# A change to a kernel

A Trainium2 kernel in raw Bass. Each change is traced through the code before it is run; then its result is given, and at the end why.

## The inputs

From the reference program:

~~~python
kernel_name = 'mk_sandwich_d1_jaxref_r4_adb6c4'
~~~

The reference program's inputs, by name, type and shape:

~~~text
L0_attn_hidden_states: float32 [4, 1024, 256]
L0_attn_attention_mask: float32 [4, 256]
L0_attn_rel_embeddings: float32 [128, 256]
L0_attn_Wq: float32 [256, 256]
L0_attn_bq: float32 [256]
L0_attn_Wk: float32 [256, 256]
L0_attn_bk: float32 [256]
L0_attn_Wv: float32 [256, 256]
L0_attn_bv: float32 [256]
L0_attn_Wo: float32 [256, 256]
L0_attn_bo: float32 [256]
L0_attn_ln_scale: float32 [256]
L0_attn_ln_bias: float32 [256]
L0_ffn_W1: float32 [8, 256, 1024]
L0_ffn_b1: float32 [8, 1024]
L0_ffn_W2: float32 [8, 1024, 256]
L0_ffn_b2: float32 [8, 256]
L0_ffn_Wr: float32 [256, 8]
L0_ffn_br: float32 [8]
~~~

## The kernel

This version passes the check below. Parts that the changes do not touch are left out, as marked.

~~~python
from contextlib import ExitStack
import numpy as np
import concourse.bass as bass
from concourse import mybir
from concourse.alu_op_type import AluOpType as ALU
F32 = mybir.dt.float32
BF16 = mybir.dt.bfloat16
I32 = mybir.dt.int32
U32 = mybir.dt.uint32
ACT = mybir.ActivationFunctionType
AX = mybir.AxisListType
P = 128
B, S, D = 4, 1024, 256
TOK = B * S
NT = TOK // P
H, DH = 16, 16
N = B * H
QT = S // P
# ... lines 19 to 23 left out
ET = NT + E - 1
W3 = 3 * P
BAND = 2 * P - 1
# ... lines 27 to 43 left out
def constants():
# ... lines 45 to 52 left out
    for v in range(BAND):
        for tab, r, table in ((0, P - 1 - v, c2p), (1, v - (P - 1), p2c)):
            pick[tab, table(r), v] += 1
            pick[tab, right, v] -= 1
    pick[:, left, BAND] += 1
    pick[:, right, BAND] -= 1
# ... lines 59 to 67 left out
    side = np.zeros((P, 2, 8), np.float32)
    side[np.arange(P), :, np.arange(P) // DH] = 1.0
    steps = np.zeros((P, ET + 8 + P + NT), np.float32)
    steps[:, :ET + 8 + P] = np.concatenate([np.arange(ET), np.arange(8), np.arange(P)])
    steps[:, ET + 8 + P:] = np.arange(NT)[None, :] * P + np.arange(P)[:, None] + 1
# ... lines 73 to 75 left out
    return dict(c_pick=pick, c_masks=masks, c_fold=fold, c_side=side, c_steps=steps, c_sel=sel)
def build(nc, x, Wq, bq, Wk, bk, Wv, bv, Wo, bo, rel_emb, ln_s, ln_b, W1, b1, W2, b2, Wr, br,
          c_pick, c_masks, c_fold, c_side, c_steps, c_sel, out):
    ctx = ExitStack()
    with ctx:
        sem = Rack(lambda name: ctx.enter_context(nc.semaphore(name)))
        def dram(name, shape, dt=F32):
            return nc.dram_tensor(name, shape, dt)
        xn_d = dram("xn_d", [TOK, D])
        split_d = dram("split_d", [2, TERMS, N * DH, S], BF16)
        far_d = dram("far_d", [2, N, 2, PARTS, S], BF16)
# ... lines 87 to 90 left out
        ctx_d = dram("ctx_d", [N, P, 2 * P])
        share_d = dram("share_d", [N, S])
# ... lines 93 to 130 left out
def spread(nc, sem, Wk, bk, rel_emb, c_pick, c_masks, c_side, pick_d, posT_d):
    with ExitStack() as ctx:
        def sb(name, shape, dt=F32):
            return ctx.enter_context(nc.sbuf_tensor("s_" + name, shape, dt))
# ... lines 135 to 140 left out
        side = sb("side", [P, 2, 8])
# ... lines 142 to 155 left out
        def _(sp):
            loads = [(wk[:, :, :], Wk.rearrange("(k p) n -> p k n", p=P)),
                     (bk_row[:, :], bk.rearrange("(a n) -> a n", a=1)),
                     (pick[:, 0, :], c_pick[0, :, :]), (pick[:, 1, :], c_pick[1, :, :]),
                     (masks[:, :, :], c_masks), (side[:, :, :], c_side), (rel[:, :], rel_emb)]
# ... lines 161 to 165 left out
            for tab in range(2):
                for n, (first, step, many) in enumerate((KSLOTS, QSLOTS)[tab]):
                    for slot in range(first, first + step * many, step):
# ... lines 169 to 208 left out
        def _(dve):
            dve.wait_ge(loaded, 16 * 7)
            dve.wait_ge(act_made, 3)
            for c in range(2):
                for s in range(2):
                    last = nc.vector.tensor_scalar(far_w[:, c, :, s], side[:, 0, :], posT[:, c, s:s + 1], None, ALU.mult)
# ... lines 215 to 219 left out
def project(nc, sem, spent, x, Wq, bq, Wk, bk, Wv, bv, bo, c_masks, posT_d, xn_d, split_d, far_d, v_d):
# ... lines 221 to 224 left out
    with ExitStack() as ctx:
        def sb(name, shape, dt=F32):
            return ctx.enter_context(nc.sbuf_tensor("p_" + name, shape, dt))
# ... lines 228 to 266 left out
        def _(sp):
# ... lines 268 to 290 left out
            for s in range(-2, NG + 1):
# ... lines 292 to 299 left out
                if live(g):
                    b, half = g // 2, g % 2
                    sp.wait_ge(lo_made, g + 1)
                    for m in range(4):
                        for n, (first, step, many) in enumerate((QSLOTS, KSLOTS)[m // 2]):
                            at = ((m // 2 * TERMS + first) * (N * DH) + b * D + m % 2 * P) * S + half * G
                            sp.dma_start(view(split_d, at, [[S, P], [step * N * DH * S, many], [1, G]]),
                                         part[g % 2][:, n, m, :].unsqueeze(1).to_broadcast([P, many, G])
                                         ).then_inc(split_out[g % 2], 16)
                    sp.wait_ge(far_lo_made, g + 1)
                    for m in range(4):
                        at = (m // 2 * N + b * H + m % 2 * 8) * 2 * PARTS * S + half * G
# ... lines 312 to 324 left out
        def _(dve):
# ... lines 326 to 328 left out
            for s in range(-3, NG + 1):
# ... lines 330 to 362 left out
                if live(g):
# ... lines 364 to 369 left out
                    nc.vector.tensor_tensor(v32[g % 2][:, :, 0:H * VDIM].rearrange("p t (h e) -> p t h e", e=VDIM)[:, :, :, 0:DH],
                                            v_ps[:, :, :].rearrange("p t (h e) -> p t h e", e=DH),
                                            bv_b[:, :].rearrange("p (h e) -> p h e", e=DH).unsqueeze(1).to_broadcast([P, GT, H, DH]),
# ... lines 373 to 405 left out
                    keep_qk(g, 0)
                if live(back):
                    act.wait_ge(far_made, back + 1)
                    if back >= 2:
                        act.wait_ge(far_out[back % 2], 16 * 4 * (back // 2))
                    nc.scalar.copy(far_part[back % 2][:, 0, :], far_ps[:, :]).then_inc(far_hi_made, 1)
                if live(g):
                    keep_qk(g, 1)
                if live(ahead):
                    normal(ahead, 0)
                    normal(ahead, 1)
                if live(g):
                    keep_qk(g, 2)
                if live(back):
                    act.wait_ge(rest_made, back + 1)
                    nc.scalar.copy(part[back % 2][:, 1, :, :], rest[:, :, :]).then_inc(mid_made, 1)
                if live(g):
                    keep_qk(g, 3)
                if live(ahead):
                    normal(ahead, 2)
                    normal(ahead, 3)
                if live(back):
                    act.wait_ge(far_rest_made, back + 1)
                    nc.scalar.copy(far_part[back % 2][:, 1, :], far_rest[:, :]).then_inc(far_mid_made, 1)
                if live(s + 1):
                    act.wait_ge(x_turned, s + 2)
                    if s + 1 >= 2:
                        act.wait_ge(v_made, s)
                    nc.scalar.copy(xT[(s + 1) % 2][:, :, :], xT_ps[:, :, :]).then_inc(xT_made, 1)
                if live(g):
                    act.wait_ge(qk_kept, 4 * g + 4)
                    if g >= 2:
                        act.wait_ge(split_out[g % 2], 16 * 12 * (g // 2))
                    nc.scalar.copy(part[g % 2][:, 0, :, :], qk32[g % 2][:, :, :]).then_inc(hi_made, 1)
        @block.tensor
        def _(pe):
            def turn(g):
                pe.wait_ge(xn_made, GT * (g + 1))
                if g >= 1:
                    pe.wait_ge(xT_made, g)
                for t in range(GT):
                    for k in range(2):
                        last = nc.tensor.transpose(xT_ps[:, k, t * P:(t + 1) * P], xn[g % NB][:, t, k * P:(k + 1) * P],
                                                   masks[:, 4, :])
                last.then_inc(x_turned, 1)
            pe.wait_ge(loaded, 16 * 9)
            turn(0)
            for g in range(NG):
                pe.wait_ge(xT_made, g + 1)
                for m in range(4):
                    w, j = (wq, wk)[m // 2], 4 * g + m
                    if j >= 3:
                        pe.wait_ge(qk_kept, j - 2)
                    for k in range(2):
                        last = nc.tensor.matmul(qk_ps[j % 3][:, :], w[:, k, m % 2 * P:(m % 2 + 1) * P], xT[g % 2][:, k, :],
                                                start=(k == 0), stop=(k == 1))
                    last.then_inc(qk_made, 1)
                if g + 1 < NG:
                    turn(g + 1)
                if g >= 1:
                    pe.wait_ge(v_kept, g)
                for t in range(GT):
                    for k in range(2):
                        last = nc.tensor.matmul(v_ps[:, t, :], xT[g % 2][:, k, t * P:(t + 1) * P], wv[:, k, :],
                                                start=(k == 0), stop=(k == 1))
                last.then_inc(v_made, 1)
                pe.wait_ge(qk_kept, 4 * g + 4)
                if g >= 1:
                    pe.wait_ge(far_rest_made, g)
                for m in range(4):
                    last = nc.tensor.matmul(far_ps[32 * m:32 * m + 32, :], far_w[:, m % 2, :], qk32[g % 2][:, m, :],
                                            start=True, stop=True, skip_group_check=True)
                last.then_inc(far_made, 1)
        @block.gpsimd
        def _(pool):
            pool.wait_ge(loaded, 16 * 9)
            for g in range(NG):
                pool.wait_ge(xn_made, GT * (g + 1))
                if g >= 2:
                    pool.wait_ge(xn_out[g % 2], 16 * (g // 2))
# ... lines 486 to 492 stand in the diff
    FAR = KROWS + PARTS
    BATCH = H
    MROW = XROWS
    ROWS = XROWS + PARTS
    SPOT = 2 * P
    TABLE = QT * SPOT
    PITCH = 2 * TABLE
    PIECES = ((0, 3), (3, QT))
    EDGES = ((0, 3), (3, QT - 1))
    TS = N * QT
    COLUMNS = [([0], [1, 2, 3], [4, 5, 6, 7]), ([0, 1], [2, 3], [4, 5, 6, 7]), ([1, 2], [3, 4], [0], [5, 6, 7]),
               ([2, 3], [4, 5], [0, 1], [6, 7]), ([3, 4], [5, 6], [0, 1, 2], [7]), ([4, 5], [6, 7], [0, 1, 2, 3]),
               ([5, 6], [7], [0], [1, 2, 3, 4]), ([6, 7], [0, 1], [2, 3, 4, 5])]
    with ExitStack() as ctx:
        def sb(name, shape, dt=F32):
            return ctx.enter_context(nc.sbuf_tensor("t_" + name, shape, dt))
        def ps(name, shape):
            return ctx.enter_context(nc.psum_tensor("t_" + name, shape, F32))
        masks = sb("masks", [P, 5, P])
        ident16 = sb("ident16", [P, P], BF16)
        ones, after_rows, before_rows = (sb(w, [9, S], BF16) for w in ("ones", "after_rows", "before_rows"))
        quest, after, before = ([sb(f"{w}{i}", [ROWS, S], BF16) for i in range(BUFS)] for w in ("quest", "after", "before"))
# ... lines 515 to 521 stand in the diff
        top = [sb(f"top{i}", [P, QT]) for i in range(2)]
        top_rest = sb("top_rest", [P, 2, QT])
        top_part = [sb(f"top_part{i}", [P, PARTS, QT], BF16) for i in range(2)]
        topT = [sb(f"topT{i}", [PARTS * QT, P], BF16) for i in range(2)]
        probsT = [sb(f"probsT{i}", [P, S]) for i in range(3)]
        made = [sb(f"made{i}", [P, 2 * P]) for i in range(2)]
        scores_ps = [ps(f"scores{i}", [P, S]) for i in range(2)]
        flip_ps = [ps(f"flip{i}", [P, S // 2]) for i in range(2)]
        table_ps = ps("table_ps", [P, 2, 2 * P])
        sum_ps = ps("sum_ps", [P, 512])
        const_in, rows_in, set_up = sem("t_const_in"), sem("t_rows_in"), sem("t_set_up")
        before_set, ident_made, twin_made = sem("t_before_set"), sem("t_ident_made"), sem("t_twin_made")
        rows_set = [sem(f"t_rows_set{i}") for i in range(BUFS)]
        hats_in = [sem(f"t_hats_in{i}") for i in range(BUFS)]
        top_in = [sem(f"t_top_in{i}") for i in range(BUFS)]
        vals_in = [sem(f"t_vals_in{i}") for i in range(2)]
        skew_out = [[sem(f"t_skew_out{i}{h}") for h in range(2)] for i in range(2)]
        skew_in = [[sem(f"t_skew_in{i}{h}") for h in range(2)] for i in range(2)]
        ctx_out = [sem(f"t_ctx_out{i}") for i in range(2)]
        table_made, table_kept = sem("t_table_made"), sem("t_table_kept")
        side_kept, edge_made, near_made = sem("t_side_kept"), sem("t_edge_made"), sem("t_near_made")
        scored, seen, peaked, leveled = sem("t_scored"), sem("t_seen"), sem("t_peaked"), sem("t_leveled")
        split_made, top_turned, top_kept = sem("t_split_made"), sem("t_top_turned"), sem("t_top_kept")
        flipped, expd, summed, sum_kept = sem("t_flipped"), sem("t_expd"), sem("t_summed"), sem("t_sum_kept")
        def live(s):
            return 0 <= s < TS
        def band_of(t):
            return max(t - 1, 0), min(t + 2, QT)
        block = ctx.enter_context(nc.Block())
        @block.sync
        def _(sp):
            part, far = N * DH * S, PARTS * S
            def load_unit(n):
                i = n % BUFS
                if n >= BUFS:
                    sp.wait_ge(flipped, 2 * QT * (n - BUFS + 1))
                for dst, side_at in ((after[i], TERMS * part), (quest[i], 0)):
                    sp.dma_start(dst[0:KROWS, :], view(split_d, side_at + n * (DH * S), [[part, TERMS], [S, DH], [1, S]])
                                 ).then_inc(hats_in[i], 16)
                for dst, far_at, many in ((quest[i][FAR:FAR + 6, :], n * (2 * far), 2 * PARTS),
                                          (after[i][KROWS:FAR, :], (N + n) * (2 * far) + far, PARTS),
                                          (before[i][KROWS:FAR, :], (N + n) * (2 * far), PARTS)):
                    sp.dma_start(dst, view(far_d, far_at, [[S, many], [1, S]])).then_inc(hats_in[i], 16)
            def load_vals(b):
                if b >= 2:
                    sp.wait_ge(summed, QT * BATCH * (b - 1))
                sp.dma_start(vals[b % 2][:, :, :], view(v_d, b * (S * VROW), [[VROW, P], [P * VROW, QT], [1, VROW]])
                             ).then_inc(vals_in[b % 2], 16)
            def skew_write(n, h):
                sp.wait_ge(table_kept, n * QT + 4 * h + 4)
                if n >= 2:
                    sp.wait_ge(skew_in[n % 2][0], 16 * 2 * (n // 2))
                    sp.wait_ge(skew_in[n % 2][1], 16 * 2 * (n // 2))
                sp.dma_start(view(skew_d, n % 2 * (P * PITCH) + h * 4 * SPOT + 1, [[PITCH, P], [TABLE, 2], [1, 4 * SPOT]]),
                             table[n % 2][:, h, :, :, :].rearrange("p a u v -> p a (u v)")).then_inc(skew_out[n % 2][h], 16)
            def skew_read(n, h):
                if n >= 2:
                    sp.wait_ge(scored, (n - 2) * QT + 4 * h + 4)
                    sp.wait_ge(seen, (n - 2) * QT + 4 * h + 4)
                sp.wait_ge(skew_out[n % 2][h], 16 * (n // 2 + 1))
                lo, hi = PIECES[h]
                for tab in range(2):
                    sp.dma_start(near[n % 2][:, tab, lo:hi, P:W3],
                                 view(skew_d, n % 2 * (P * PITCH) + tab * TABLE + lo * SPOT + P,
                                      [[PITCH - 1, P], [SPOT, hi - lo], [1, SPOT]])).then_inc(skew_in[n % 2][h], 16)
            def store(n):
                sp.wait_ge(sum_kept, n + 1)
                sp.dma_start(view(ctx_d, n * (P * 2 * P), [[2 * P, P], [1, 2 * P]]), made[n % 2][:, :]
                             ).then_inc(ctx_out[n % 2], 16)
            for semaphore in spent:
# ... lines 592 to 615 stand in the diff
        def _(pe):
            ident = masks[:, 4, :]
            def make_table(x):
                n, u = x // QT, x % QT
                i = n % BUFS
                if u == 0:
# ... lines 622 to 628 stand in the diff
                nc.tensor.matmul(table_ps[:, 1, :], after[i][0:KROWS, u * P:(u + 1) * P], rows[:, n % H, 1, :],
                                 start=False, stop=True).then_inc(table_made, 1)
            def score(s):
                n, t = s // QT, s % QT
                i, out = n % BUFS, scores_ps[s % 2]
                if s >= 2:
                    pe.wait_ge(seen, s - 1)
                if s == 0:
                    pe.wait_ge(const_in, 16)
                    pe.wait_ge(ident_made, 1)
                if t == 0 and n < BUFS:
                    pe.wait_ge(rows_set[n], 16 * 3)
                if t == 0:
                    pe.wait_ge(twin_made, n + 1)
                at = 0
                for piece in COLUMNS[t]:
                    size = len(piece) * P
                    keys = after[i] if piece[0] <= t else before[i]
                    nc.tensor.matmul(out[:, at:at + size], quest[i][0:XROWS, t * P:(t + 1) * P],
                                     keys[0:XROWS, piece[0] * P:piece[0] * P + size],
                                     start=at % 512 == 0, stop=(at >= 512 and at + size == S), skip_group_check=True)
                    at += size
                pe.wait_ge(near_made, n * 2 + (1 if t < 3 else 2))
                lo, hi = band_of(t)
                for j in range(lo, hi):
                    last = nc.tensor.matmul(out[:, (j - lo) * P:(j - lo + 1) * P],
                                            near[n % 2][:, 1, j, (t - j + 1) * P:(t - j + 2) * P], ident,
                                            start=False, stop=(j == hi - 1), is_transpose=True, skip_group_check=True)
                last.then_inc(scored, 1)
            def flip(s, half):
                n, j = s // QT, s % QT
                i, out = n % BUFS, flip_ps[half]
                if j == 0 and half == 0:
                    pe.wait_ge(top_in[i], 16 * (n // BUFS + 1))
                if s >= 1:
                    pe.wait_ge(expd, 2 * s - 1 + half)
                lo, hi = 4 * half, 4 * half + 4
                first = True
                for keys, a, z in ((before[i], lo, min(hi, j - 1)), (after[i], max(lo, j + 2), hi)):
                    if z > a:
                        last = nc.tensor.matmul(out[:, (a - lo) * P:(z - lo) * P], keys[:, j * P:(j + 1) * P],
                                                quest[i][:, a * P:z * P], start=first, stop=False, skip_group_check=True)
                        first = False
                ready = n * QT + min(j + 2, QT)
                pe.wait_ge(leveled, ready)
                for t in range(max(lo, j - 1), min(hi, j + 2)):
                    at = (j - band_of(t)[0]) * P
                    last = nc.tensor.matmul(out[:, (t - lo) * P:(t - lo + 1) * P], band[n % 2][:, t, at:at + P], ident,
                                            start=False, stop=True, is_transpose=True, skip_group_check=True)
                last.then_inc(flipped, 1)
            def weigh(s):
                n, j = s // QT, s % QT
                pe.wait_ge(expd, 2 * s + 2)
                b, h = n // BATCH, n % BATCH
                if j == 0:
                    if h == 0:
                        pe.wait_ge(vals_in[b % 2], 16 * (b // 2 + 1))
                    if n >= 1:
                        pe.wait_ge(sum_kept, n)
                for g in range(4):
                    last = nc.tensor.matmul(sum_ps[32 * g:32 * g + 32, 0:2 * P], vals[b % 2][:, j, h * VDIM:h * VDIM + 32],
                                            probsT[s % 3][:, g * 2 * P:(g + 1) * 2 * P],
                                            start=(j == 0), stop=(j == QT - 1), skip_group_check=True)
                last.then_inc(summed, 1)
            def turn_top(n):
                pe.wait_ge(split_made, 5 * (n + 1))
                pe.wait_ge(table_kept, min(n * QT + QT + AHEAD + 2, TS))
                nc.tensor.matmul(table_ps[0:PARTS * QT, 0, 0:P],
                                 top_part[n % 2][:, :, :].rearrange("p a t -> p (a t)"), ident16[:, :],
                                 start=True, stop=True).then_inc(top_turned, 1)
            pe.wait_ge(rows_in, 16)
            for s in range(-AHEAD, TS + LAG + 1):
                back = s - LAG
                if live(back):
                    flip(back, 0)
                if live(s + AHEAD):
                    make_table(s + AHEAD)
                if live(back):
                    flip(back, 1)
                if live(s):
# ... lines 709 to 711 left out
                if s > QT and s % QT == 1 and s // QT <= N:
                    turn_top(s // QT - 1)
        @block.vector
        def _(dve):
            def look(s):
                n, t = s // QT, s % QT
                lo, hi = band_of(t)
                wide, c = (hi - lo) * P, s % 2
                at = (lo - t + 1) * P
# ... lines 721 to 728 left out
                                               accum_out=most[:, c, 0:1]).then_inc(seen, 1)
                dve.wait_ge(seen, s + 1)
                if t == 0 and n >= 2:
                    dve.wait_ge(leveled, (n - 1) * QT)
                    dve.wait_ge(split_made, 5 * (n - 1))
                nc.vector.tensor_scalar(peak[:, c, :], most[:, c, :], 1.0, None, ALU.mult, ALU.max,
                                        accum_out=top[n % 2][:, t:t + 1]).then_inc(peaked, 1)
            def level(s):
                n, t = s // QT, s % QT
                lo, hi = band_of(t)
                wide = (hi - lo) * P
                dve.wait_ge(peaked, s + 1)
                nc.vector.tensor_scalar(band[n % 2][:, t, 0:wide], band[n % 2][:, t, 0:wide], top[n % 2][:, t:t + 1],
                                        None, ALU.subtract).then_inc(leveled, 1)
            nc.vector.memset(ones[:, :], 1.0).then_inc(set_up, 1)
            nc.vector.memset(after_rows[:, :], -1.0).then_inc(set_up, 1)
            dve.wait_ge(set_up, 2)
            nc.vector.memset(after_rows[0:6, :], 1.0).then_inc(set_up, 1)
            dve.wait_ge(set_up, 3)
            nc.vector.memset(after_rows[0:3, :], 0.0).then_inc(set_up, 1)
            dve.wait_ge(const_in, 16)
            nc.vector.tensor_copy(ident16[:, :], masks[:, 4, :]).then_inc(ident_made, 1)
            for s in range(TS):
                look(s)
                if s >= 1:
                    level(s - 1)
            level(TS - 1)
        @block.scalar
        def _(act):
            def keep_table(x):
                n, u = x // QT, x % QT
                h = u // 4
                act.wait_ge(table_made, x + 1)
                if u % 4 == 0 and n >= 2:
                    act.wait_ge(skew_out[n % 2][h], 16 * (n // 2))
                    act.wait_ge(side_kept, (n - 2) * 2 + h + 1)
                nc.scalar.copy(table[n % 2][:, h, :, u % 4, :], table_ps[:, :, :]).then_inc(table_kept, 1)
            def exponent(s, half):
                act.wait_ge(flipped, 2 * s + half + 1)
                if s >= 3 and half == 0:
                    act.wait_ge(summed, s - 2)
                nc.scalar.activation(probsT[s % 3][:, half * 512:(half + 1) * 512], flip_ps[half][:, :], ACT.Exp,
                                     scale=SCALE).then_inc(expd, 1)
            def twin(n):
                i = n % BUFS
                act.wait_ge(hats_in[i], 16 * HATS * (n // BUFS + 1))
                nc.scalar.copy(before[i][0:KROWS, :], after[i][0:KROWS, :]).then_inc(twin_made, 1)
            def keep_top(n):
                act.wait_ge(top_turned, n + 1)
                if n >= 2:
                    act.wait_ge(top_in[(n - 2) % BUFS], 16 * ((n - 2) // BUFS + 1))
                nc.scalar.copy(topT[n % 2][:, :], table_ps[0:PARTS * QT, 0, 0:P]).then_inc(top_kept, 1)
                act.wait_ge(top_kept, n + 1)
                nc.scalar.dma_start(quest[n % BUFS][MROW:ROWS, :], topT[n % 2][:, :]).then_inc(top_in[n % BUFS], 16)
            def keep_sum(n):
                act.wait_ge(summed, QT * (n + 1))
                if n >= 2:
                    act.wait_ge(ctx_out[n % 2], 16 * (n // 2))
                nc.scalar.copy(made[n % 2][:, :], sum_ps[:, 0:2 * P]).then_inc(sum_kept, 1)
            act.wait_ge(set_up, 4)
            act.wait_ge(before_set, 3)
            for i in range(BUFS):
                for dst, src in ((quest[i][KROWS:FAR, :], ones[0:3, :]), (after[i][FAR:ROWS, :], after_rows[:, :]),
                                 (before[i][FAR:ROWS, :], before_rows[:, :])):
                    nc.scalar.dma_start(dst, src).then_inc(rows_set[i], 16)
            for s in range(-AHEAD, TS + LAG + 1):
                back = s - LAG
                if live(back):
                    exponent(back, 0)
                if live(s + AHEAD):
                    keep_table(s + AHEAD)
                if live(back):
                    exponent(back, 1)
                if s % QT == 4 and 0 <= s // QT + 1 < N:
                    twin(s // QT + 1)
                if live(back - 1) and (back - 1) % QT == QT - 1:
                    keep_sum((back - 1) // QT)
                if s > QT and s % QT == 1 and s // QT <= N:
                    keep_top(s // QT - 1)
        @block.gpsimd
# ... lines 809 to 817 stand in the diff
                lo, hi = EDGES[h]
                many = hi - lo
                tail = near[i][:, :, lo:hi, 2 * P:W3]
                head = near[i][:, :, lo + 1:hi + 1, 0:P]
                above = masks[:, 0, :].unsqueeze(1).to_broadcast([P, many, P])
                if step == 0:
                    pool.wait_ge(skew_in[i][h], 16 * 2 * (n // 2 + 1))
                    nc.gpsimd.tensor_tensor(head[:, 0, :, :], tail[:, 0, :, :], above, ALU.mult).then_inc(edge_made, 1)
# ... lines 826 to 837 stand in the diff
                    nc.gpsimd.tensor_tensor(head[:, 1, :, :], head[:, 1, :, :], above, ALU.mult).then_inc(edge_made, 1)
                else:
                    pool.wait_ge(edge_made, done + 3)
                    nc.gpsimd.tensor_tensor(tail, tail, masks[:, 1, :].unsqueeze(1).unsqueeze(1).to_broadcast([P, 2, many, P]),
                                            ALU.mult).then_inc(edge_made, 1)
                    pool.wait_ge(edge_made, done + 5)
                    pool.sem_inc(near_made, 1)
            def split_top(n):
                i, done = n % 2, 5 * n
                if n >= 2:
                    pool.wait_ge(top_turned, n - 1)
                pool.wait_ge(peaked, QT * (n + 1))
                nc.gpsimd.tensor_copy(top_part[i][:, 0, :], top[i][:, :]).then_inc(split_made, 1)
                pool.wait_ge(split_made, done + 1)
                nc.gpsimd.tensor_tensor(top_rest[:, 0, :], top[i][:, :], top_part[i][:, 0, :], ALU.subtract
                                        ).then_inc(split_made, 1)
                pool.wait_ge(split_made, done + 2)
                nc.gpsimd.tensor_copy(top_part[i][:, 1, :], top_rest[:, 0, :]).then_inc(split_made, 1)
                pool.wait_ge(split_made, done + 3)
                nc.gpsimd.tensor_tensor(top_rest[:, 1, :], top_rest[:, 0, :], top_part[i][:, 1, :], ALU.subtract
# ... lines 858 to 865 stand in the diff
            pool.wait_ge(before_set, 2)
            nc.gpsimd.memset(before_rows[0:3, :], 1.0).then_inc(before_set, 1)
# ... lines 868 to 877 stand in the diff
                        for step in of:
                            edge(n, h, step)
                if live(s) and t == QT - 1:
                    split_top(u)
def mix(nc, sem, spent, x, xn_d, ctx_d, share_d, Wo, ln_s, ln_b, Wr, br, b1, W2, b2, c_masks, c_steps, c_sel, rows_d, bias_d,
        total_d, w2_all, idx_in, idx_out, expert_i):
    G = 2
    NG = NT // G
    LAG = 2
    BUFS, XBUFS = 4, 6
    KC = HID // P
    HOTS = 8
    with ExitStack() as ctx:
        def sb(name, shape, dt=F32):
            return ctx.enter_context(nc.sbuf_tensor("m_" + name, shape, dt))
        def ps(name, shape):
            return ctx.enter_context(nc.psum_tensor("m_" + name, shape, F32))
        wo, wr = sb("wo", [P, 2, D]), sb("wr", [P, 2, E])
        ls_b, lb_b, br_b = sb("ls_b", [P, D]), sb("lb_b", [P, D]), sb("br_b", [P, E])
        masks, steps = sb("masks", [P, 5, P]), sb("steps", [P, ET + 8 + P + NT])
        heads, share = ([sb(f"{w}{i}", [P, 2, G * P]) for i in range(BUFS)] for w in ("heads", "share"))
        totals, inverse = sb("totals", [P, 4 * P]), sb("inverse", [P, 4 * P])
        xn = [sb(f"xn{i}", [P, G, D]) for i in range(BUFS)]
        xt = [sb(f"xt{i}", [P, G, D]) for i in range(XBUFS)]
        y1, y4, y5, x2, xf = ([sb(f"{w}_{i}", [P, G, D]) for i in range(BUFS)] for w in ("y1", "y4", "y5", "x2", "xf"))
        headsT = [sb(f"headsT{i}", [P, 2, G * P]) for i in range(2)]
        xfT = [sb(f"xfT{i}", [P, 2, G * P]) for i in range(2)]
        eps = sb("eps", [P, 2])
        stats, mv = sb("stats", [P, 2, 3, G, 6]), sb("mv", [P, 2, 3, G, 2])
        root, inv, shift = (sb(w, [P, 2, 3, G]) for w in ("root", "inv", "shift"))
        out_ps = [ps(f"out_ps{i}", [P, G, D]) for i in range(2)]
        xf_ps = ps("xf_ps", [P, 2, G * P])
        logit_ps = ps("logit_ps", [P, 512])
        rank_ps = ps("rank_ps", [P, 512])
        before_ps, count_ps = rank_ps[:, 0:NT * E], rank_ps[:, NT * E:2 * NT * E]
        const_ps = ps("const_ps", [P, 512])
        b1_sb, b2_sb, sel = sb("b1", [P, E, KC]), sb("b2", [E, D]), sb("sel", [P, E])
        r1 = sb("r1", [P, E, KC, 32])
        sums, total = sb("sums", [P, D]), sb("total", [E, D])
        loaded, ready = sem("m_loaded"), sem("m_ready")
        heads_in, xn_in, x2_out, xf_out = ([sem(f"m_{w}{i}") for i in range(BUFS)]
                                           for w in ("heads_in", "xn_in", "x2_out", "xf_out"))
        xt_in = [sem(f"m_xt_in{i}") for i in range(XBUFS)]
        const_in, const_out, r1_made = sem("m_const_in"), sem("m_const_out"), sem("m_r1_made")
        w2_in = [sem("m_w2_in0"), sem("m_w2_in1")]
        const_made, sums_made, total_made, total_kept = (sem("m_const_made"), sem("m_sums_made"), sem("m_total_made"),
                                                         sem("m_total_kept"))
        hot_made, inverted = sem("m_hot_made"), sem("m_inverted")
        totals_in, inverse_made, share_out = sem("m_totals_in"), sem("m_inverse_made"), sem("m_share_out")
        headsT_made, out_made = sem("m_headsT_made"), sem("m_out_made")
        y1_made, y4_half, y4_made, x2_made = (sem("m_y1_made"), sem("m_y4_half"), sem("m_y4_made"), sem("m_x2_made"))
        norm_made = [sem(f"m_norm{i}_made") for i in range(3)]
        stats_made, mv_made, root_made, inv_made, shift_made = (
            sem("m_stats_made"), sem("m_mv_made"), sem("m_root_made"), sem("m_inv_made"), sem("m_shift_made"))
        xf_turned, xfT_made, logit_made = sem("m_xf_turned"), sem("m_xfT_made"), sem("m_logit_made")
        SORTED = 35
        sorting, sorted_pe = sem("m_sorting"), sem("m_sorted_pe")
        hot = sb("hot", [P, NT, E])
        logits, rank, first = sb("logits", [P, NT, E]), sb("rank", [P, E]), sb("first", [P, NT, E])
        peak = [sb(f"peak{i}", [P, NT]) for i in range(2)]
        scan = [sb(f"scan{i}", [P, NT, E]) for i in range(2)]
        counts, base = sb("counts", [P, NT, E]), sb("base", [P, E])
        tiles = sb("tiles", [P, E])
        ends = [sb(f"ends{i}", [P, E]) for i in range(2)]
        places, chosen = sb("places", [P, NT, E]), sb("chosen", [P, NT, E])
        place, tile, lane = sb("place", [P, NT]), sb("tile", [P, NT]), sb("lane", [P, NT])
        behind, expert, expert_c = sb("behind", [P, ET, E]), sb("expert", [P, ET]), sb("expert_c", [P, ET])
        lane_hot = [sb(f"lane_hot{i}", [P, HOTS, P]) for i in range(2)]
        tile_hot = [sb(f"tile_hot{i}", [P, HOTS, ET]) for i in range(2)]
        token_hot = [sb(f"token_hot{i}", [P, HOTS, ET]) for i in range(2)]
        token, empty, target = sb("token", [P, ET]), sb("empty", [P, ET]), sb("target", [P, ET])
        def rows_of(tensor, g, wide=1, part=0):
            return view(tensor, g * G * P * wide * D + part * D, [[wide * D, P], [P * wide * D, G], [1, D]])
        def norms_at(s):
            live = [i for i in range(3) if 0 <= s - LAG * i < NG]
            return live[0], live[-1] + 1
        STEPS = NG + 2 * LAG
        norms_before = [sum(norms_at(r)[1] - norms_at(r)[0] for r in range(s)) for s in range(STEPS + 1)]
        block = ctx.enter_context(nc.Block())
        @block.sync
        def _(sp):
# ... lines 959 to 986 left out
            loads = [(masks[:, :, :], c_masks), (wo[:, :, :], Wo.rearrange("(k p) n -> p k n", p=P)),
                     (ls_b[:, :], row(ln_s, D)), (lb_b[:, :], row(ln_b, D)),
                     (wr[:, :, :], Wr.rearrange("(k p) n -> p k n", p=P)),
                     (br_b[:, :], row(br, E)), (steps[:, :], c_steps)]
# ... lines 991 to 1023 left out
        def _(dve):
# ... lines 1025 to 1046 left out
            for s in range(STEPS):
# ... lines 1048 to 1051 left out
                lo, hi = norms_at(s)
                c = s % 2
                for i in reversed(range(lo, hi)):
# ... lines 1055 to 1061 left out
                for i in range(lo, hi):
# ... lines 1063 to 1070 left out
                nc.vector.reciprocal(inv[:, c, lo:hi, :], root[:, c, lo:hi, :]).then_inc(inv_made, 1)
                dve.wait_ge(inv_made, s + 1)
                nc.vector.scalar_tensor_tensor(shift[:, c, lo:hi, :], mv[:, c, lo:hi, :, 0], -1.0, inv[:, c, lo:hi, :],
# ... lines 1074 to 1080 left out
            nc.vector.tensor_scalar(rank[:, :], steps[:, ET:ET + E], -1.0, float(E), ALU.mult, ALU.add)
            dve.wait_ge(logit_made, NG)
            link(nc.vector.tensor_tensor(logits[:, :, :], logit_ps[:, 0:NT * E].rearrange("p (t e) -> p t e", e=E),
                                         br_b[:, :].unsqueeze(1).to_broadcast([P, NT, E]), ALU.add))
            link(nc.vector.tensor_reduce(peak[0][:, :], logits[:, :, :], AX.X, ALU.max))
            link(nc.vector.tensor_tensor(first[:, :, :], logits[:, :, :],
                                         peak[0][:, :].unsqueeze(2).to_broadcast([P, NT, E]), ALU.is_equal))
            link(nc.vector.tensor_tensor(chosen[:, :, :], first[:, :, :],
                                         rank[:, :].unsqueeze(1).to_broadcast([P, NT, E]), ALU.mult))
            link(nc.vector.tensor_reduce(peak[1][:, :], chosen[:, :, :], AX.X, ALU.max))
            assert count[0] == 5
            link(nc.vector.tensor_tensor(hot[:, :, :], chosen[:, :, :],
                                         peak[1][:, :].unsqueeze(2).to_broadcast([P, NT, E]), ALU.is_equal))
# ... lines 1094 to 1113 left out
            nc.vector.tensor_tensor(behind[:, :, :], steps[:, 0:ET].unsqueeze(2).to_broadcast([P, ET, E]),
                                    end[:, :].unsqueeze(1).to_broadcast([P, ET, E]), ALU.is_ge)
# ... lines 1116 to 1122 left out
            link(nc.vector.tensor_tensor(places[:, :, :], chosen[:, :, :],
                                         tiles[:, :].unsqueeze(1).to_broadcast([P, NT, E]), ALU.add))
# ... lines 1125 to 1130 left out
            for k in range(NT // HOTS):
# ... lines 1132 to 1134 left out
                link(nc.vector.tensor_tensor(tile_hot[i][:, :, :], steps[:, 0:ET].unsqueeze(1).to_broadcast([P, HOTS, ET]),
                                             tile[:, a:z].unsqueeze(2).to_broadcast([P, HOTS, ET]), ALU.is_equal))
                nc.vector.tensor_tensor(token_hot[i][:, :, :], tile_hot[i][:, :, :],
                                        steps[:, ET + 8 + P + a:ET + 8 + P + z].unsqueeze(2).to_broadcast([P, HOTS, ET]),
                                        ALU.mult).then_inc(hot_made, 1)
                nc.vector.tensor_tensor(lane_hot[i][:, :, :],
                                        steps[:, ET + 8:ET + 8 + P].unsqueeze(1).to_broadcast([P, HOTS, P]),
                                        lane[:, a:z].unsqueeze(2).to_broadcast([P, HOTS, P]), ALU.is_equal
# ... lines 1143 to 1151 left out
        def _(act):
# ... lines 1153 to 1157 left out
            for s in range(STEPS):
                lo, hi = norms_at(s)
# ... lines 1160 to 1163 left out
                if lo == 0:
                    last = nc.scalar.activation(root[:, c, 0, :], mv[:, c, 0, :, 1], ACT.Sqrt, bias=eps[:, 0:1])
                if hi > 1:
                    a = max(lo, 1)
                    last = nc.scalar.activation(root[:, c, a:hi, :], mv[:, c, a:hi, :, 1], ACT.Sqrt, bias=eps[:, 1:2])
# ... lines 1169 to 1172 left out
                for i in range(lo, hi):
# ... lines 1174 to 1259 left out
        def _(pool):
            def wide(row):
                return row[:, :].unsqueeze(1).to_broadcast([P, G, D])
# ... lines 1263 to 1285 left out
        def sb(name, shape, dt=F32):
            return ctx.enter_context(nc.sbuf_tensor("e_" + name, shape, dt))
# ... lines 1288 to 1478 left out
~~~

## The check

Each version is built for the chip and then run in the instruction-level simulator with its race detector on. The run must end, and the outputs must be finite and agree with the reference within bounds. A version can fail by a data race, a semaphore race, a deadlock, NaN or inf, wrong values, a read of memory that it has not written, or a refusal by the build. The simulator fills memory that was never written with NaN and refuses most reads of bytes that still belong to an earlier tile.

## Change 1, to the kernel above

~~~diff
--- before.py
+++ after.py
@@ -486,7 +486,7 @@
                 nc.gpsimd.tensor_tensor(xnb[g % 2][:, :, :], xn[g % NB][:, :, :],
                                         bo_b[:, :].unsqueeze(1).to_broadcast([P, GT, D]), ALU.add).then_inc(xnb_made, 1)
 def attend(nc, sem, spent, c_masks, split_d, far_d, v_d, pick_d, skew_d, ctx_d):
-    AHEAD = 2 * QT
+    AHEAD = 2 * QT + QT // 2
     LAG = QT + 5
     BUFS = 6
     HATS = 5
@@ -515,7 +515,7 @@
         rows = sb("rows", [KROWS, H, 2, 2 * P], BF16)
         vals = [sb(f"vals{i}", [P, QT, VROW]) for i in range(2)]
         table = [sb(f"table{i}", [P, 2, 2, 4, SPOT]) for i in range(2)]
-        side = [sb(f"side{i}", [P, 2, QT]) for i in range(2)]
+        side = [sb(f"side{i}", [P, 2, QT]) for i in range(3)]
         near = [sb(f"near{i}", [P, 2, QT, W3]) for i in range(2)]
         band = [sb(f"band{i}", [P, QT, W3]) for i in range(2)]
         most, peak = sb("most", [P, 2, 2]), sb("peak", [P, 2, 2])
@@ -592,24 +592,22 @@
                 sp.sem_clear(semaphore)
             sp.dma_start(rows[:, :, :, :].rearrange("p h a v -> p (h a v)"), pick_d[:, :]).then_inc(rows_in, 16)
             for u in range(-4, N + 3):
+                if 0 <= u + 2 < N:
+                    skew_write(u + 2, 0)
                 if 0 <= u + 1 < N:
                     skew_read(u + 1, 1)
-                if 0 <= u + 2 < N:
-                    skew_write(u + 2, 0)
                 if 0 <= u + 4 < N:
                     load_unit(u + 4)
                 if u == -4:
                     sp.dma_start(masks[:, :, :], c_masks).then_inc(const_in, 16)
+                    load_vals(0)
+                if 0 <= u + 2 < N:
+                    skew_write(u + 2, 1)
+                    skew_read(u + 2, 0)
                 if 0 <= u - 2 < N:
                     store(u - 2)
-                if u == -4:
-                    load_vals(0)
                 if u % BATCH == 4 and u // BATCH + 1 < B:
                     load_vals(u // BATCH + 1)
-                if 0 <= u + 2 < N:
-                    skew_read(u + 2, 0)
-                if 0 <= u + 2 < N:
-                    skew_write(u + 2, 1)
             for i in range(2):
                 sp.wait_ge(ctx_out[i], 16 * (N // 2))
         @block.tensor
@@ -622,7 +620,7 @@
                     pe.wait_ge(hats_in[i], 16 * HATS * (n // BUFS + 1))
                 if x >= 1:
                     pe.wait_ge(table_kept, x)
-                if x >= AHEAD and x % QT == 2:
+                if x >= AHEAD and (x - AHEAD) % QT == 2:
                     pe.wait_ge(top_kept, (x - AHEAD) // QT)
                 nc.tensor.matmul(table_ps[:, 0, :], quest[i][0:KROWS, u * P:(u + 1) * P], rows[:, n % H, 0, :],
                                  start=True, stop=False)
@@ -809,9 +807,9 @@
         def _(pool):
             def keep_side(n, h):
                 pool.wait_ge(table_kept, n * QT + 4 * h + 4)
-                if n >= 2:
-                    pool.wait_ge(edge_made, (n - 2) * 10 + (5 if h == 0 else 10))
-                nc.gpsimd.tensor_copy(side[n % 2][:, :, 4 * h:4 * h + 4], table[n % 2][:, h, :, :, BAND]).then_inc(side_kept, 1)
+                if n >= 3:
+                    pool.wait_ge(edge_made, (n - 3) * 10 + 10)
+                nc.gpsimd.tensor_copy(side[n % 3][:, :, 4 * h:4 * h + 4], table[n % 2][:, h, :, :, BAND]).then_inc(side_kept, 1)
             def edge(n, h, step):
                 i = n % 2
                 done = (n * 2 + h) * 5
@@ -826,12 +824,12 @@
                 elif step == 1:
                     pool.wait_ge(side_kept, n * 2 + h + 1)
                     nc.gpsimd.tensor_tensor(head[:, 1, :, :], tail[:, 1, :, :],
-                                            side[i][:, 1, lo + 1:hi + 1].unsqueeze(2).to_broadcast([P, many, P]),
+                                            side[n % 3][:, 1, lo + 1:hi + 1].unsqueeze(2).to_broadcast([P, many, P]),
                                             ALU.subtract).then_inc(edge_made, 1)
                 elif step == 2:
                     pool.wait_ge(edge_made, done + 1)
                     nc.gpsimd.tensor_tensor(tail[:, 0, :, :], tail[:, 0, :, :],
-                                            side[i][:, 0, lo:hi].unsqueeze(2).to_broadcast([P, many, P]),
+                                            side[n % 3][:, 0, lo:hi].unsqueeze(2).to_broadcast([P, many, P]),
                                             ALU.subtract).then_inc(edge_made, 1)
                 elif step == 3:
                     pool.wait_ge(edge_made, done + 2)
@@ -858,8 +856,8 @@
                                         ).then_inc(split_made, 1)
                 pool.wait_ge(split_made, done + 4)
                 nc.gpsimd.tensor_copy(top_part[i][:, 2, :], top_rest[:, 1, :]).then_inc(split_made, 1)
-            steps = ((2, 0, (0, 1)), (3, 0, (2,)), (4, 0, (3,)), (5, 0, (4,)),
-                     (6, 1, (0, 1)), (7, 1, (2,)), (8, 1, (3,)), (9, 1, (4,)))
+            steps = ((1, 0, (0, 1)), (2, 0, (2,)), (3, 0, (3,)), (4, 0, (4,)),
+                     (5, 1, (0, 1)), (6, 1, (2,)), (8, 1, (3,)), (9, 1, (4,)))
             nc.gpsimd.memset(before_rows[:, :], -1.0).then_inc(before_set, 1)
             pool.wait_ge(before_set, 1)
             nc.gpsimd.memset(before_rows[0:6, :], 0.0).then_inc(before_set, 1)
@@ -868,10 +866,10 @@
             pool.wait_ge(const_in, 16)
             for s in range(-AHEAD, TS):
                 u, t = s // QT, s % QT
-                if t == 0 and 0 <= u + 1 < N:
-                    keep_side(u + 1, 1)
+                if t == 0 and 0 <= u + 2 < N:
+                    keep_side(u + 2, 0)
                 if t == 4 and 0 <= u + 2 < N:
-                    keep_side(u + 2, 0)
+                    keep_side(u + 2, 1)
                 for at, h, of in steps:
                     n = (s - at) // QT + 1
                     if (s - at) % QT == 0 and 0 <= n < N:
~~~

### Trace

Step 1. Hunks in order.
- `AHEAD` goes from 16 to 20. This moves `make_table`, `keep_table`, the `turn_top` wait and the Pool start.
- `side` goes from two to three buffers of [P, 2, 8] fp32, 64 bytes more per partition.
- SP loop: `skew_write(u+2,0)` moves before `skew_read(u+1,1)`; `skew_write(u+2,1)` moves before `skew_read(u+2,0)`; both move before `store`; `load_vals(0)` moves up. Touches skew_d, near, skew_out, skew_in.
- `make_table`: the `top_kept` wait is re-phased to `(x - AHEAD) % QT == 2`.
- `keep_side`: slot n % 3, wait `edge_made >= (n-3)*10+10`.
- `edge` steps 1 and 2: read `side[n % 3]`.
- `steps`: `at` values 2..9 become 1,2,3,4,5,6,8,9.
- Pool loop: `keep_side(u+2,0)` at t == 0, `keep_side(u+2,1)` at t == 4.

Step 2. Is the wider lead fed in time? `make_table(s+20)` at s=-20 is x=0 and needs hats of unit 0, loaded at SP u=-4. Middle: x=8(u+4) is made at s=8u+12. `load_unit(u+4)` waits `flipped >= 16*(u-1)`, whose last flip is back=8u-9, PE step s=8u+4. That is earlier than 8u+12. SP's first wait in trip u, table_kept 8u+20, is produced at s=8u-1. `skew_write(u+2,1)` wants 8u+24, made at s=8u+3. `skew_read(u+2,0)` wants scored 8u+4, also s=8u+3, and its data serve the score at s=8u+16. No cycle appears.

Step 3. Does `skew_write(u+2,0)` ahead of `skew_read(u+1,1)` overwrite anything? The two use opposite parities of skew_d. For p=127 the read's in-row offset ends at 128-127+1792+255=2048, so it does not cross from parity 0 into parity 1. The same-parity reader of unit u is closed by `sp.wait_ge(skew_in[n % 2][1], 16 * 2 * (n // 2))`; that read was issued in trip u-1. `skew_read(n,0)` needs offsets 1..895, inside the h=0 write of 1..1024. `skew_read(n,1)` also reads h=0 bytes, and SP already waited skew_out[..][0] for `skew_read(n,0)` a trip before.

Step 4. `turn_top(n)` runs at s=8n+9 and waits table_kept 8n+30. ACT has x=8n+29 at that same step, so the last make_table before it is covered. At s=8n+10 `make_table` gets x=8n+30, with (x-20)%8==2, and waits top_kept n+1, which `keep_top(n)` gives at s=8n+9. The first use, s=2, waits for 0. After the last make_table, successive `turn_top`s are separated by `pe.wait_ge(top_in[i], ...)` in `flip` at s=8n+13, so table_ps is drained by then.

Step 5. `keep_side(n)`: at Pool s=8(n-2) it waits table_kept 8n+4, whose x=8n+3 is made at PE s=8n-17. The second half at s=8n-12 wants 8n+8, made at PE s=8n-13. `keep_table` wants side_kept of n-2, which Pool issues at its step 8(n-4). The slot n%3 was last read by steps 1 and 2 of unit n-3, all before count 10(n-3)+8, so a wait of (n-3)*10+10 covers them. The 64 added bytes are small.

Step 6. Now the `steps` tuple. The loop is `for at, h, of in steps`, with n = (s-at)//8+1 when (s-at)%8==0. Residues before: 2,3,4,5,6,7,0,1, all distinct. After: 1,2,3,4,5,6,0,1. Entries `(1, 0, (0, 1))` and `(9, 1, (4,))` share residue 1. At s=1 the first gives n=1 and the last gives n=(1-9)//8+1=0. In tuple order Pool therefore executes edge(1,0,0), edge(1,0,1), then edge(0,1,4). In general edge(n+1,0,0) and edge(n+1,0,1) now precede edge(n,1,4), for every n up to N-2. In the old order the fifth step of (n,1) came at 8n+1 and the next unit began at 8n+2.

Step 7. Could the new order deadlock? edge(1,0,0) waits skew_in[1][0] >= 32, from `skew_read(1,0)` in SP trip u=-1, which needs only table_kept 16 (s=-5). In general that read is possible at PE step 8n-4, while near_made 2n+2 is first demanded at score s=8n+3. Pool gets through.

Step 8. What do the counts in edge(0,1,4) mean now? done=(0*2+1)*5=5. Each edge step increments `edge_made` once. Values in issue order: (0,0,0..4) give 1..5; (0,1,0..3) give 6..9; edge(1,0,0) gives 10; edge(1,0,1) gives 11; edge(0,1,4) gives 12. Its opening wait, `done + 3` = 8, is satisfied by steps 0 to 2 of (0,1), so the inputs are fine. Its closing lines are `pool.wait_ge(edge_made, done + 5)`, that is 10, then `pool.sem_inc(near_made, 1)`. Ten is reached by edge(1,0,0). The increment of edge(0,1,4) itself is the twelfth, so the wait does not hold for the multiply into `tail`.

Step 9. Does anything else hold back `sem_inc`? It is a sequencer-side increment with no engine instruction attached. The PSUM page of the Trainium skill states that such an increment waits only for prior instructions to be dispatched, not completed. So near_made becomes 2 while the write of near[0][:, 0:2, 3:7, 2P:3P] may be in flight.

Step 10. Who reads those bytes on that signal? PE `score(3)` waits `near_made >= 2`; `score(4)`, t=4, reads near[0][:,1,3,2P:3P], because t-j+1=2. There is no further near_made wait in between that requires more than 2 before unit 1. The `scored` and `seen` chain does not include edge_made. Vector's `look` takes the band columns too, though its reading lines are left out; the PE read suffices. Later Pool waits, such as edge(1,0,3) needing 12, lead to near_made 3, which unit 0's scores do not wait for. The write and the read are therefore unordered.

Step 11. Do the remaining waits survive? edge(1,0,2) has done=10 and wants 11, reached after both of its own first steps. edge(1,0,4) closes at 15, and with the interleaved increment the total is exactly 15 after its own step, so h=0 stays right. Only the h=1 closing is wrong, each unit except the last, where no later unit interleaves. All `edge_made` increments come from Pool's single queue, so the fault shows as missing protection of memory more than as competing increments from different engines.

Step 12. Weighing: the ring of three, the SP reordering, and the top_kept phase close. The residue clash at 1 lets near_made fire before the last tail multiply of half 1, from unit 0 onwards. A race detector should flag Pool's write of `near` against PE's (or Vector's) read. Wrong values are possible only if the timing actually lets stale tails through, and a semaphore-race report is the lesser alternative. The forecast is a data race.

Verdict before the run: it fails with a data race (chance of passing: 4 in 100).

### Result

The version failed with a data race.

~~~text
RaceCondition: Single-core race (core 0)
READ(t_near0) without proper synchronization with prior op WRITE(t_near0) which is Pool instruction #33, but this READ is only synchronized with Pool instructions through #31.
Prior Instruction I-25446 :  PL TensorTensor wait:S[t_edge_made]>=8 out=[dt.float32@t_near0_set+1408:[[6144, 128], [3072, 2], [384, 4], [1, 128]]] in=[dt.float32@t_near0_set+1408:[[6144, 128], [3072, 2], [384, 4], [1, 128]], dt.float32@t_masks_set+128:[[640, 128], [0, 2], [0, 4], [1, 128]]] op=AluOpType.mult  update:S[t_edge_made]++1
Current Instruction I-16225 : DVE TENSOR_TENSOR_REDUCE_ADD_MAX wait:S[t_near_made]>=2 out=[dt.float32@t_band0_set+1152:[[3072, 128], [1, 384]], dt.float32@t_most_set+2:[[4, 128], [1, 1]]] in=[dt.float32@t_scores1_set:[[1024, 128], [1, 384]], dt.float32@t_near0_set+1152:[[6144, 128], [1, 384]], -300000000000000000000000000000000000000, 1] isa_opcode=174 verify=True op_name=TENSOR_TENSOR_REDUCE_ADD_MAX rd1_en=True subdim=0 shape=CustomDveShape.TTSS imm2=0.0 row=1 perf_max=0 stateful=False 
~~~

## Trying a fix

Step 8 found it: Pool #33, waiting `edge_made` >= 8, is edge(0,1,4), and #31, the tenth increment, is edge(1,0,0). The reader is Vector's `look(3)`, step 10's second candidate, at near_made >= 2. Putting the residue-1 finisher first restores contiguous counts.

~~~diff
--- before.py
+++ after.py
@@ -857,6 +857,6 @@
                 pool.wait_ge(split_made, done + 4)
                 nc.gpsimd.tensor_copy(top_part[i][:, 2, :], top_rest[:, 1, :]).then_inc(split_made, 1)
-            steps = ((1, 0, (0, 1)), (2, 0, (2,)), (3, 0, (3,)), (4, 0, (4,)),
-                     (5, 1, (0, 1)), (6, 1, (2,)), (8, 1, (3,)), (9, 1, (4,)))
+            steps = ((9, 1, (4,)), (1, 0, (0, 1)), (2, 0, (2,)), (3, 0, (3,)), (4, 0, (4,)),
+                     (5, 1, (0, 1)), (6, 1, (2,)), (8, 1, (3,)))
             nc.gpsimd.memset(before_rows[:, :], -1.0).then_inc(before_set, 1)
             pool.wait_ge(before_set, 1)
~~~

At s = 8n+1 Pool now issues edge(n,1,4) before edge(n+1,0,0), so `done + 5` again counts the tail multiply itself, for every n. No wait, buffer or offset changes. edge(n,1,4) needs only earlier edges, so no new cycle appears, and near_made still arrives before the score at s = 8n+3 demands it. The remaining risk is a second fault in the SP reordering or the longer lead that this race hid; recounting those found none. Chance of passing: 90 in 100.

The patched version passed the check.

The pass bears out the cause, and the patch cures the fault: the closing count again stands for the tail multiply. The patched version was not run on a chip. The patch adds no wait and keeps all the `at` values, so no part of the change is given up. The longer lead, the ring of three and the reordered SP trip passed only together with it; no run tested any of them alone.

## Why change 1 failed

The rule comes from the code: with absolute targets on one counter, and all increments from one in-order queue, a wait for a count covers the intended instruction only if its increment is among the first that many issued. Issuing the edges in the order of their numbers is enough for that. `done` numbers the edges unit by unit, half by half.

Before the change, the `at` values rose from 2 to 9, less than the 8 steps of a unit apart, which kept that order; the patched tuple keeps it by position where two entries share a step.

A chip could be harmed by the failing version (not run): by the PSUM page's rule that step 9 cites, Vector could read the tail before it is masked.

The trace in hindsight. The forecast was right, by the real cause. Steps 6 and 8 decided it: the shared residue and the recount. Step 10 followed the PE at t = 4; the reported reader is Vector at t = 3, which that step named as a second reader while noting that part of its code was left out.

Step 3 is false where it says the read "ends at 128-127+1792+255=2048". That holds for table 0 only. Table 1 adds 2048 and reaches 4096, the first element of the parity-1 area. The doubt still closes: parity 1's writes start at + 1, and that element is the last one that parity 0's own h = 1 write fills.

The patched version settles the doubts about the SP reordering, the ring and `AHEAD` for the check only.

To carry over. When a schedule table is retimed and its instructions signal through one counter with absolute targets, write out the order in which the entries of neighbouring units are issued, in tuple order where they share a step, and recount which instruction supplies each awaited value.
